# A change to a kernel

A Trainium2 kernel in raw Bass. Each change is traced through the code before it is run; then its result is given, and at the end why.

## The inputs

From the reference program:

~~~python
kernel_name = 'mk_recurrent_d2_jaxref_r8_1ae5a8'
~~~

The reference program's inputs, by name, type and shape:

~~~text
L0_attn_x: float32 [4, 1024, 256]
L0_attn_wq: float32 [256, 256]
L0_attn_wk: float32 [256, 256]
L0_attn_wv: float32 [256, 256]
L0_attn_wo: float32 [256, 256]
L0_ffn_w1: float32 [704, 256]
L0_ffn_w2: float32 [704, 256]
L0_ffn_w3: float32 [256, 704]
L1_attn_W_attn: float32 [256, 768]
L1_attn_b_attn: float32 [768]
L1_attn_W_proj: float32 [256, 256]
L1_attn_b_proj: float32 [256]
L1_ffn_w_gate: float32 [256, 1024]
L1_ffn_w_up: float32 [256, 1024]
L1_ffn_w_down: float32 [1024, 256]
~~~

## The kernel

This version passes the check below. Parts that the changes do not touch are left out, as marked.

~~~python
from contextlib import ExitStack
import concourse.bass as bass
from concourse import mybir
F32 = mybir.dt.float32
F32R = mybir.dt.float32r
BF16 = mybir.dt.bfloat16
ALU = mybir.AluOpType
ACT = mybir.ActivationFunctionType
AX = mybir.AxisListType
P = 128
BANK = 512
B, T, D = 4, 1024, 256
HEADS, DH = 16, 16
KI = D // P
TILES = T // P
HG = 4
GROUPS = HEADS // HG
HC = P // DH
VW = 32
HID = (704, 1024)
EPS_LN = 1e-5
NEG = -1e30
LOWEST = -3e38
SPLITS = 96
# ... lines 25 to 30 left out
S_QB, S_KB, S_VB, S_PB = 0, KI, 2 * KI, 2 * KI + D
S_END = 2 * KI + 2 * D
BASE = 512
# ... lines 34 to 56 left out
def ternary_weights(nc, name, raw_dram, width, out, pieces, floor, eps, count, gammas):
    with ExitStack() as ctx:
# ... lines 59 to 69 left out
        half = ctx.enter_context(nc.sbuf_tensor(f"{name}_half", [P, 2, n], F32))
# ... lines 71 to 107 left out
def layer_norm_dve(nc, dve, k, sems, bufs):
    x_loaded, bn_done, stats_done, rstd_done, xn_done, stood_alone, xn_free = sems
    x_in, xn, bn, mv, var_eps, rstd = bufs
    dve.wait_ge(x_loaded, BASE + (k + 1) * 16)
    for i in range(4):
        nc.vector.bn_stats(bn[:, i], x_in[:, i]).then_inc(bn_done, 1)
    for i in range(4):
        if i == 0:
            dve.wait_ge(bn_done, BASE + k * 4 + 4)
            dve.sem_inc(stood_alone, 1)
        nc.vector.bn_aggr(mv[:, i], bn[:, i]).then_inc(stats_done, 1)
    dve.wait_ge(stats_done, BASE + k * 5 + 4)
    nc.vector.tensor_scalar(var_eps[:], mv[:, :, 1], EPS_LN, None, ALU.add).then_inc(stats_done, 1)
    dve.wait_ge(rstd_done, BASE + k + 1)
    dve.wait_ge(xn_free[0], BASE + xn_free[1])
    for i in range(4):
        ins = nc.vector.tensor_scalar(xn[:, i], x_in[:, i], mv[:, i, 0:1], rstd[:, i:i + 1],
                                      ALU.subtract, ALU.mult)
    ins.then_inc(xn_done, 1)
def ffn_pass(nc, known, layer, x_dram, g_dram, w_up_parts, w_down_parts, gammas, consts):
    sparse = layer == 1
    NCH = 4 if sparse else 3
    BLOCKS = B * T // BANK
    BT = BANK // P
# ... lines 132 to 134 left out
    with ExitStack() as ctx:
# ... lines 136 to 138 left out
        def sem(nm):
            counts.append(semaphore(nc, known, f"ffn_{nm}"))
            return counts[-1]
        x_in = sb("x_in", [P, BT, D], F32)
        xn = sb("xn", [P, BT, D], F32)
        bn = sb("bn", [P, BT, 6], F32)
        mv = sb("mv", [P, BT, 2], F32)
        var_eps = sb("var_eps", [P, BT], F32)
        rstd = sb("rstd", [P, BT], F32)
# ... lines 148 to 160 left out
        ps_xT = ctx.enter_context(nc.psum_tensor(f"f{layer}_ps_xT", [P, KI, BANK], F32))
        ps_down = ctx.enter_context(nc.psum_tensor(f"f{layer}_ps_down", [P, 2, BANK], F32))
        x_loaded, bn_done, stats_done, rstd_done, xn_done = (
            sem("x_loaded"), sem("bn_done"), sem("stats_done"), sem("rstd_done"), sem("xn_done"))
        half_set, stood_alone = sem("half_set"), sem("stood_alone")
        turned, xT_high, xT_ready = sem("turned"), sem("xT_high"), sem("xT_ready")
# ... lines 167 to 176 left out
        def rows(v, k):
            return v[bass.ds(k, 1)].rearrange("o p i d -> p (o i) d")
# ... lines 179 to 200 left out
            def inverse_deviation(k):
                pool.wait_ge(stats_done, BASE + k * 5 + 5)
                nc.gpsimd.tensor_tensor(rstd[:], var_eps[:], minus_half[:], ALU.pow).then_inc(rstd_done, 1)
# ... lines 204 to 282 left out
        ln_sems = (x_loaded, bn_done, stats_done, rstd_done, xn_done, stood_alone)
        ln_bufs = (x_in, xn, bn, mv, var_eps, rstd)
        @block.vector
        def _(dve):
            def norm(k):
                layer_norm_dve(nc, dve, k, ln_sems + ((xT_ready, k * KI),), ln_bufs)
            def low_xT(k):
                for ki in range(KI):
                    dve.wait_ge(xT_high, BASE + k * KI + ki + 1)
                    nc.vector.tensor_tensor(xT[1][:, ki], ps_xT[:, ki], xT[0][:, ki].bitcast(F32),
                                            ALU.subtract).then_inc(xT_ready, 1)
# ... lines 294 to 353 left out
        def _(pe):
            def turn(k):
                for ki in range(KI):
                    if ki == 0:
                        pe.wait_ge(xn_done, BASE + k + 1)
                    pe.wait_ge(xT_ready, BASE + (k - 1) * KI + ki + 1)
                    for i in range(BT):
                        ins = nc.tensor.transpose(ps_xT[:, ki, i * P:(i + 1) * P], xn[:, i, ki * P:(ki + 1) * P], ident)
                    ins.then_inc(turned, 1)
            def up(k, half):
                for m in range(NCH):
# ... lines 365 to 368 left out
                    for which, taken, full in ((0, gate_taken, gate_full), (1, hid_done, up_full)):
                        pe.wait_ge(taken, BASE + n - 1)
                        out = ps_up[0:w, 2 * n_par(half, m) + which]
                        for ki in range(KI):
                            for c, (wp, xp) in enumerate(passes):
                                ins = nc.tensor.matmul(out, w_up_parts[wp][:, which, ki, half * NCH + m, 0:w],
# ... lines 375 to 377 left out
            def down(k, half):
# ... lines 379 to 382 left out
                for i in range(BT):
                    for m in range(NCH):
                        w = MEMB[half * NCH + m]
                        for c, (wp, hp) in enumerate(passes):
                            ins = nc.tensor.matmul(
# ... lines 388 to 392 left out
                ins.then_inc(down_done, 1)
            turn(0)
            up(0, 0)
            up(0, 1)
            with pe.Fori(1, BLOCKS) as k:
                turn(k)
                down(k - 1, 0)
                up(k, 0)
                down(k - 1, 1)
                up(k, 1)
            down(BLOCKS - 1, 0)
# ... lines 404 to 411 stand in the diff
PROJECT = [[("q", c, 0), ("q", c, 1), ("k", c, 0), ("k", c, 1), ("v", c, 0), ("v", c, 1)] for c in range(KI)]
NORM = [("x", u, ki) for u in range(2) for ki in range(KI)]
OUTS = [("o", 2), ("o", 3)]
TURN_SLOT, BACK_SLOT, HIGH_SLOT = 22, 26, 29
BEHIND = 16
# ... lines 417 to 423 stand in the diff
            at[g][40] = ("m", (g + 1) % GROUPS)
# ... lines 425 to 444 stand in the diff
    HT = TILES // 2
    RP = 12
    BLKS = BANK // VW
    NE, NM = 3, 3
    with ExitStack() as ctx:
        def sb(nm, shape, dt):
            return ctx.enter_context(nc.sbuf_tensor(f"a{layer}_{nm}", shape, dt))
        def ps(nm, n):
            return ctx.enter_context(nc.psum_tensor(f"a{layer}_{nm}", [P, n, BANK], F32))
        counts = []
        def sem(nm):
            counts.append(semaphore(nc, known, f"att_{nm}"))
            return counts[-1]
        x_in = sb("x_in", [P, HT, D], F32)
        bn = sb("bn", [P, HT, 6], F32)
        mv = sb("mv", [P, HT, 2], F32)
        var_eps = sb("var_eps", [P, HT], F32)
        rstd = sb("rstd", [P, HT], F32)
        minus_half = sb("minus_half", [P, HT], F32)
        xT = [sb(f"xT{i}", [P, KI, T], F32R) for i in range(2)]
        qk = sb("qk", [P, 2, BANK], F32)
        rest = sb("rest", [P, 2, BANK], F32)
        parts = sb("parts", [P, 2, 3, T], BF16)
        q_stack = sb("q_stack", [P, HEADS, T], BF16)
        k_stack = sb("k_stack", [P, HEADS, T], BF16)
        v = sb("v", [P, TILES, HEADS, VW], F32)
        max_in = sb("max_in", [P, 2, 2, HG, TILES], F32)
# ... lines 472 to 483 left out
        x_old = sb("x_old", [P, 4, D], F32)
# ... lines 485 to 490 left out
        x_loaded, bn_done, stats_done, rstd_done, xn_done = (
            sem("x_loaded"), sem("bn_done"), sem("stats_done"), sem("rstd_done"), sem("xn_done"))
        const_set, dve_set, stood_alone = sem("const_set"), sem("dve_set"), sem("stood_alone")
        small_full = sem("small_full")
        xT_high, xT_ready = sem("xT_high"), sem("xT_ready")
        qk_ready, high_done, rest_done, mid_done, low_done = (
            sem("qk_ready"), sem("high_done"), sem("rest_done"), sem("mid_done"), sem("low_done"))
        parts_stored, stack_loaded, v_ready = sem("parts_stored"), sem("stack_loaded"), sem("v_ready")
        max_full, max_taken = sem("max_full"), sem("max_taken")
        neg_step = sem("neg_step")
        max_step, max_split, maxT_ready, maxT_loaded = sem("max_step"), sem("max_split"), sem("maxT_ready"), sem("maxT_loaded")
        masked = sem("masked")
        exp_full, exp_done, pv_done = sem("exp_full"), sem("exp_done"), sem("pv_done")
# ... lines 504 to 511 stand in the diff
        x_pair = x_dram.rearrange("(k i p) d -> k p i d", i=2, p=P)
        g_pair = g_dram.rearrange("(k i p) d -> k p i d", i=2, p=P)
        out_pair = out_dram.rearrange("(k i p) d -> k p i d", i=2, p=P)
        def rows(view, k):
            return view[bass.ds(k, 1)].rearrange("o p i d -> p (o i) d")
        def pair_of(buf, i):
# ... lines 518 to 530 stand in the diff
            return group_no(b, g) * len(STEPS) + s
        def lead_tile(g, n):
            groups, tile = (1, n + LEAD) if n + LEAD < SLOTS else (2, n + LEAD - SLOTS)
            return (g + groups) // GROUPS, (g + groups) % GROUPS, tile
        def width(t, j):
            start = max(j * P, t * BANK)
            return start, (t + 1) * BANK - start
        @block.sync
        def _(sp):
            for s in counts:
                sp.sem_inc(s, BASE)
            def load_x(b, u):
                sp.wait_ge(xT_ready, BASE + (b * 2 + u) * KI)
                sp.dma_start(x_in[:], rows(x_half, b * 2 + u)).then_inc(x_loaded, 16)
            def stack(b, c):
                sp.wait_ge(low_done, BASE + (b * KI + c) * 4 + 4)
                sp.wait_ge(stack_loaded, BASE + (b * KI + c - 1) * 192)
                sp.dma_start(stack_dram[c].rearrange("q w p t -> p q w t"), parts[:]).then_inc(parts_stored, 16)
                sp.wait_ge(parts_stored, BASE + (b * KI + c + 1) * 16)
                sp.wait_ge(pv_done, BASE + step_no(b - 1, 2 * c + 1, len(STEPS) - 1) + 1)
                for s in range(SPLITS // DH):
                    for dst, w, which in ((q_stack, 0, Q_PARTS[s]), (k_stack, 1, K_PARTS[s])):
                        sp.dma_start(dst[s * DH:(s + 1) * DH, c * HC:(c + 1) * HC, :],
                                     stack_dram[c, w, which].rearrange("(h d) t -> d h t", d=DH)).then_inc(stack_loaded, 16)
            def load_max(b, g):
                if g == 0:
                    sp.wait_ge(const_set, BASE + CONSTS_SET)
                sp.wait_ge(maxT_ready, BASE + group_no(b, g) + 1)
                for h in range(HG):
# ... lines 560 to 606 stand in the diff
            def rest_of(b, c, n):
                no = (b * KI + c) * 4 + n
                w, cols = n // 2, slice((n % 2) * BANK, (n % 2 + 1) * BANK)
                pool.wait_ge(high_done, BASE + no + 1)
                pool.wait_ge(low_done, BASE + no - 1)
                nc.gpsimd.tensor_tensor(rest[:, n % 2], qk[:, n % 2], parts[:, w, 0, cols],
                                        ALU.subtract).then_inc(rest_done, 1)
            def low_part(b, c, n):
                no = (b * KI + c) * 4 + n
                w, cols = n // 2, slice((n % 2) * BANK, (n % 2 + 1) * BANK)
                pool.wait_ge(mid_done, BASE + no + 1)
                nc.gpsimd.tensor_tensor(parts[:, w, 2, cols], rest[:, n % 2], parts[:, w, 1, cols],
                                        ALU.subtract).then_inc(low_done, 1)
            zero = pool.to_reg(0.0)
            def mask(b, g, s):
                at = s * HG % RP
                pool.wait_ge(exp_done, BASE + step_no(b, g, s) * HG + HG)
# ... lines 624 to 641 left out
            def normalise(b, g, t):
                no = group_no(b, g) * 2 + t
                pool.wait_ge(inverted, BASE + no + 1)
                pool.wait_ge(turned_back, BASE + (b * KI + g // 2) * 2 + t - 1)
                nc.gpsimd.tensor_tensor(pair[:, t, :, g % 2], turned[:, :, 0:DH],
                                        inverse[:].unsqueeze(2).broadcast_to([P, BLKS, DH]),
                                        ALU.mult).then_inc(pair_done, 1)
            def low_attention(b, c, t):
                no = (b * KI + c) * 2 + t
                pool.wait_ge(attn_high, BASE + no + 1)
                cols = slice(t * BANK, (t + 1) * BANK)
                nc.gpsimd.tensor_tensor(attn[1][:, c, cols], attn_raw[:], attn[0][:, c, cols].bitcast(F32),
                                        ALU.subtract).then_inc(attn_ready, 1)
            def add(b, i):
                no = b * 4 + i
                pool.wait_ge(ends_loaded[i % 2], BASE + (b * 2 + i // 2 + 1) * 32)
                pool.wait_ge(s_done, BASE + no + 1)
                gate, new = flat(pair_of(g_in, i)), flat(pair_of(x_old, i))
# ... lines 660 to 703 stand in the diff
                act.wait_ge(small_full, BASE + small_count(sec, it, ("x", u, ki)))
                nc.scalar.activation(xT[0][:, ki, u * BANK:(u + 1) * BANK], ps_small[:, 0],
                                     ACT.Copy).then_inc(xT_high, 1)
            def take_qk(sec, it, b, what, c, u):
                n = (2 if what == "k" else 0) + u
                no = (b * KI + c) * 4 + n
                act.wait_ge(small_full, BASE + small_count(sec, it, (what, c, u)))
                act.wait_ge(rest_done, BASE + no - 1)
                scale, bias = 1.0, 0.0
                if what == "q":
                    scale = s_qscale if layer == 0 else DH ** -0.5
                if biased:
                    at = (S_QB if what == "q" else S_KB) + c
                    bias = small[:, at:at + 1]
                nc.scalar.activation(qk[:, n % 2], ps_small[:, 0], ACT.Identity, scale=scale, bias=bias).then_inc(qk_ready, 1)
# ... lines 719 to 723 left out
            def middle_part(b, c, n):
                no = (b * KI + c) * 4 + n
# ... lines 726 to 728 left out
            def take_v(sec, it, b, c, u):
# ... lines 730 to 732 left out
                dst = v[:, u * HT:(u + 1) * HT, c * HC:(c + 1) * HC, 0:DH]
                src = ps_small[:, 0].rearrange("p (i h d) -> p i h d", i=HT, d=DH)
                nc.scalar.activation(dst, src, ACT.Copy).then_inc(v_ready, 1)
            def take_max(sec, it, b, g):
                act.wait_ge(small_full, BASE + small_count(sec, it, ("m", g)))
                act.wait_ge(maxT_loaded, BASE + group_no(b, g) * 64)
                src = ps_small[0:HG * MAXROWS, 0].bitcast(BF16)
                nc.scalar.activation(maxT[:], src, ACT.Copy).then_inc(maxT_ready, 1)
            def high_attention(b, c, t):
                act.wait_ge(turned_back, BASE + (b * KI + c) * 2 + t + 1)
                act.wait_ge(s_done, BASE + b * 4)
                nc.scalar.activation(attn[0][:, c, t * BANK:(t + 1) * BANK], attn_raw[:], ACT.Copy).then_inc(attn_high, 1)
            def exponential(b, g, n):
                s, h = n // HG, n % HG
                no = step_no(b, g, s) * HG + h
                _, w = width(*STEPS[s])
# ... lines 749 to 769 stand in the diff
                    take_xT(sec, it, b, key[1], key[2])
                elif kind in "qk":
                    take_qk(sec, it, b, kind, key[1], key[2])
                elif kind == "v" and not biased:
# ... lines 774 to 797 stand in the diff
                cols = slice(u * BANK, (u + 1) * BANK)
                nc.vector.tensor_tensor(xT[1][:, ki, cols], ps_small[:, 0], xT[0][:, ki, cols].bitcast(F32),
                                        ALU.subtract).then_inc(xT_ready, 1)
            def take_v(sec, it, b, c, u):
                dve.wait_ge(small_full, BASE + small_count(sec, it, ("v", c, u)))
                dve.wait_ge(pv_done, BASE + step_no(b - 1, 2 * c + 1, len(STEPS) - 1) + 1)
                dst = v[:, u * HT:(u + 1) * HT, c * HC:(c + 1) * HC, 0:DH]
                src = ps_small[:, 0].rearrange("p (i h d) -> p i h d", i=HT, d=DH)
                for i in range(HT):
                    bias = small[:, S_VB + c * P:S_VB + (c + 1) * P].rearrange("p (h d) -> p h d", d=DH)
                    ins = nc.vector.tensor_tensor(dst[:, i], src[:, i], bias, ALU.add)
                ins.then_inc(v_ready, 1)
            def maximum(b, g, tile):
                no = group_no(b, g) * SLOTS + tile
# ... lines 812 to 832 left out
            def turn(b, g, t):
                no = group_no(b, g) * 2 + t
                dve.wait_ge(pv_done, BASE + step_no(b, g, 3 if t == 0 else 11) + 1)
                dve.wait_ge(pair_done, BASE + no)
                nc.vector.transpose(turned[:].rearrange("p k c -> p (k c)"), ps_pv[:, 0]).then_inc(pv_turned, 1)
                dve.wait_ge(pv_turned, BASE + no + 1)
                nc.vector.reciprocal(inverse[:], turned[:, :, DH]).then_inc(inverted, 1)
            def turn_back(b, c, t):
                dve.wait_ge(pair_done, BASE + group_no(b, 2 * c + 1) * 2 + t + 1)
                dve.wait_ge(attn_ready, BASE + (b * KI + c) * 2 + t)
                nc.vector.transpose(attn_raw[:], pair[:, t].rearrange("p k e d -> p (k e d)")).then_inc(turned_back, 1)
            def scale_out(sec, it, b, i):
                no = b * 4 + i
                dve.wait_ge(small_full, BASE + small_count(sec, it, ("o", i)))
                dve.wait_ge(gated, BASE + no - 1)
                out = s_scaled[:, i % 2]
                if biased:
                    bias = small[:, S_PB:S_PB + D]
                    for j in range(2):
                        ins = nc.vector.tensor_tensor(out[:, j * D:(j + 1) * D], ps_small[:, 0, j * D:(j + 1) * D],
                                                      bias, ALU.add)
                    ins.then_inc(s_done, 1)
                else:
                    nc.vector.tensor_scalar(out, ps_small[:, 0], gammas[:, 5:6], None, ALU.mult).then_inc(s_done, 1)
            def small_item(sec, it, key, b):
                kind = key[0]
                if kind == "x":
                    low_xT(sec, it, b, key[1], key[2])
                elif kind == "v" and biased:
# ... lines 862 to 907 stand in the diff
            def taken(item, b):
                kind = item[0]
                if kind == "x":
                    return xT_ready, (b * 2 + item[1]) * KI + item[2] + 1
                if kind in "qk":
                    return high_done, (b * KI + item[1]) * 4 + (2 if kind == "k" else 0) + item[2] + 1
                if kind == "v":
                    return v_ready, (b * KI + item[1]) * 2 + item[2] + 1
                if kind == "m":
                    return maxT_ready, group_no(b, item[1]) + 1
                return s_done, b * 4 + item[1] + 1
            def project(b, what, c, u):
                pe.wait_ge(xT_ready, BASE + (b + 1) * 2 * KI)
                for ki in range(KI):
                    for n, (wp, xp) in enumerate(passes):
                        ins = nc.tensor.matmul(out, w_parts[wp][:, "qk".index(what), ki, c * P:(c + 1) * P],
# ... lines 924 to 926 left out
            def values(c, u):
                for i in range(HT):
                    tile = slice((u * HT + i) * P, (u * HT + i + 1) * P)
                    for ki in range(KI):
                        for n, (wp, xp) in enumerate(passes):
                            ins = nc.tensor.matmul(out[:, i * P:(i + 1) * P], xT[xp][:, ki, tile],
# ... lines 933 to 936 left out
            def turn_x(b, u, ki):
                pe.wait_ge(xn_done, BASE + b * 2 + u + 1)
                for i in range(HT):
                    ins = nc.tensor.transpose(out[:, i * P:(i + 1) * P], x_in[:, i, ki * P:(ki + 1) * P], ident)
                ins.then_inc(small_full, 1)
            def turn_max(b, g):
                pe.wait_ge(max_split, BASE + group_no(b, g) + 1)
                to = out[0:HG * MAXROWS].bitcast(BF16)
                for i in range(TILES):
                    ins = nc.tensor.transpose(to[:, i * P:(i + 1) * P],
# ... lines 947 to 958 left out
            def small_item(item, b, before):
                for it, bb in before:
                    s, count = taken(it, bb)
                    pe.wait_ge(s, BASE + count)
                kind = item[0]
                if kind == "x":
                    turn_x(b, item[1], item[2])
                elif kind in "qk":
                    project(b, kind, item[1], item[2])
                elif kind == "v":
                    values(item[1], item[2])
                elif kind == "m":
                    turn_max(b, item[1])
                else:
                    project_out(b, item[1])
            def max_tile(b, g, tile):
                no = group_no(b, g) * SLOTS + tile
# ... lines 976 to 984 left out
            def scores(b, g, n):
# ... lines 986 to 989 left out
                no = step_no(b, g, s) * HG + h
# ... lines 991 to 993 left out
                nc.tensor.matmul(ps_exp[:, n % NE, 0:w], k_stack[:, head, j * P:(j + 1) * P],
                                 q_stack[:, head, q0:q0 + w], start=True, stop=True).then_inc(exp_full, 1)
            def weigh(b, g, s):
                t, j = STEPS[s]
                q0, w = width(t, j)
                first, last = s in (0, 4), s in (3, len(STEPS) - 1)
                if s in DIAGONAL:
                    pe.wait_ge(masked, BASE + group_no(b, g) * len(DIAGONAL) + DIAGONAL.index(s) + 1)
                else:
                    pe.wait_ge(exp_done, BASE + step_no(b, g, s) * HG + HG)
                if first:
                    pe.wait_ge(pv_turned, BASE + group_no(b, g) * 2 + t)
                    if t == 0:
                        pe.wait_ge(v_ready, BASE + (b * KI + g // 2 + 1) * 2)
                for h in range(HG):
                    ins = nc.tensor.matmul(ps_pv[h * VW:(h + 1) * VW, 0, q0 - t * BANK:q0 - t * BANK + w],
# ... lines 1010 to 1051 stand in the diff
    x1_dram = nc.dram_tensor("x_after_layer_0", [B * T, D], F32).ap()
    stack_dram = nc.dram_tensor("qk_parts", [KI, 2, 3, P, T], BF16).ap()
    with ExitStack() as ctx:
        consts = ctx.enter_context(nc.sbuf_tensor("consts", [P, C_END], F32))
        small = ctx.enter_context(nc.sbuf_tensor("small", [P, S_END], F32))
        gammas = ctx.enter_context(nc.sbuf_tensor("gammas", [P, 8], F32))
        with ExitStack() as c0:
            loaded = nc.alloc_semaphore("consts_loaded")
# ... lines 1060 to 1062 left out
            def _(sp):
                sp.dma_start(consts[:], consts_dram).then_inc(loaded, 16)
                sp.dma_start(small[:], small_dram).then_inc(loaded, 16)
            @block.vector
            def _(dve):
# ... lines 1068 to 1149 left out
    def rows(a):
        return np.ascontiguousarray(a.reshape(P, -1))
# ... lines 1152 to 1173 left out
~~~

## The check

Each version is built for the chip and then run in the instruction-level simulator with its race detector on. The run must end, and the outputs must be finite and agree with the reference within bounds. A version can fail by a data race, a semaphore race, a deadlock, NaN or inf, wrong values, a read of memory that it has not written, or a refusal by the build. The simulator fills memory that was never written with NaN and refuses most reads of bytes that still belong to an earlier tile.

## Change 1, to the kernel above

~~~diff
--- before.py
+++ after.py
@@ -404,8 +404,13 @@
             down(BLOCKS - 1, 1)
 SLOTS = 48
 LEAD = 12
-NORM_SLOTS = (1, 13)
-CONSTS_SET = 5
+LN_WORK = {(0, 33): ("aggregate", 0, 0), (1, 24): ("aggregate", 1, 0)}
+for _i in range(4):
+    LN_WORK[0, 20 + 3 * _i] = ("statistics", 0, _i)
+    LN_WORK[0, 38 + 2 * _i] = ("norm", 0, _i)
+    LN_WORK[1, 12 + 3 * _i] = ("statistics", 1, _i)
+    LN_WORK[1, 28 + 2 * _i] = ("norm", 1, _i)
+CONSTS_SET = 4
 STEPS = [(0, j) for j in (0, 3, 1, 2)] + [(1, j) for j in (0, 7, 1, 6, 2, 5, 3, 4)]
 DIAGONAL = [s for s, (t, j) in enumerate(STEPS) if j * P >= t * BANK]
 PIECES = [(0, 0), (4, 0), (1, 0), (5, 0), (2, 0), (6, 0), (4, 1), (7, 0), (5, 1), (3, 0), (6, 1), (7, 1)]
@@ -417,7 +422,8 @@
 WEIGH_LAG = 6
 SPLIT_MAX_SLOT = 36
 PART_SLOTS = ((4, 7, 10, 13), (5, 8, 13, 15))
-def small_work(last):
+def small_work(kind):
+    last = kind == "last"
     at = [dict() for _ in range(GROUPS)]
     for g in range(GROUPS):
         if g < GROUPS - 1 or not last:
@@ -425,20 +431,23 @@
     for n, item in enumerate(PROJECT[1]):
         at[0][1 + 3 * n] = item
     at[GROUPS - 1].update({36: ("o", 0), 45: ("o", 1)})
+    if kind != "first":
+        at[0].update({20: ("o", 2), 26: ("o", 3)})
     if not last:
         for n, item in enumerate(NORM):
-            at[1][(8, 11, 30, 34)[n]] = item
+            at[1][(2, 5, 37, 43)[n]] = item
         for n, item in enumerate(PROJECT[0]):
             at[2][(1, 4, 9, 11, 14, 17)[n]] = item
     return at
 def is_ahead(item):
     return item[0] == "x" or (item[0] in "qkv" and item[1] == 0) or item == ("m", 0)
-def order_of(last):
-    at = small_work(last)
-    seq = [at[g][n] for g in range(GROUPS) for n in sorted(at[g])]
-    return seq + OUTS
-FIRST = NORM + PROJECT[0] + [("m", 0)]
-PER = len(order_of(False))
+def owner(item, b):
+    return b + 1 if is_ahead(item) else b - 1 if item in OUTS else b
+def order_of(kind):
+    at = small_work(kind)
+    return [at[g][n] for g in range(GROUPS) for n in sorted(at[g])]
+BEFORE = NORM + PROJECT[0] + [("m", 0)]
+PER = len(order_of("body"))
 def attention_pass(nc, known, layer, x_dram, g_dram, out_dram, stack_dram, w_parts, w_out_parts, gammas, consts, small, s_qscale):
     biased = layer == 1
     passes = [(0, 0), (0, 1)] + ([(1, 0)] if len(w_parts) == 2 else [])
@@ -504,8 +513,8 @@
         pv_turned, inverted, pair_done, turned_back = sem("pv_turned"), sem("inverted"), sem("pair_done"), sem("turned_back")
         attn_high, attn_ready = sem("attn_high"), sem("attn_ready")
         ends_loaded = [sem("ends_loaded_even"), sem("ends_loaded_odd")]
-        s_done, gated, x_added, out_stored = (
-            sem("s_done"), sem("gated"), sem("x_added"), sem("out_stored"))
+        out_stored = [sem("out_stored_even"), sem("out_stored_odd")]
+        s_done, gated, x_added = sem("s_done"), sem("gated"), sem("x_added")
         block = ctx.enter_context(nc.Block())
         ident = consts[:, C_IDENT:C_IDENT + P]
         x_half = x_dram.rearrange("(k i p) d -> k p i d", i=HT, p=P)
@@ -518,13 +527,19 @@
             return buf[:, 2 * (i % 2):2 * (i % 2) + 2]
         def flat(ap):
             return ap.rearrange("p i d -> p (i d)")
-        first_at = {key: n for n, key in enumerate(FIRST)}
-        body_at = {key: n for n, key in enumerate(order_of(False))}
-        last_at = {key: n for n, key in enumerate(order_of(True))}
-        def small_count(section, it, key):
-            if section == "first":
-                return first_at[key] + 1
-            return len(FIRST) + it * PER + (last_at if section == "last" else body_at)[key] + 1
+        order = {"before": BEFORE, "first": order_of("first"), "body": order_of("body"),
+                 "last": order_of("last"), "behind": OUTS}
+        def small_count(kind, it, key):
+            n = order[kind].index(key) + 1
+            if kind == "before":
+                return n
+            n = n + len(BEFORE)
+            if kind == "first":
+                return n
+            n = n + len(order["first"])
+            if kind == "behind":
+                return n + (B - 2) * PER + len(order["last"])
+            return n + (it - 1) * PER
         def group_no(b, g):
             return b * GROUPS + g
         def step_no(b, g, s):
@@ -560,47 +575,51 @@
                     sp.dma_start(q_stack[MAX_AT:P, g * HG + h, :],
                                  maxT[h * MAXROWS:(h + 1) * MAXROWS, :]).then_inc(maxT_loaded, 16)
             def load_ends(b, i):
-                sp.wait_ge(out_stored, BASE + (b * 4 + i - 1) * 16)
+                sp.wait_ge(out_stored[i % 2], BASE + (b * 2 + i // 2) * 16)
                 sp.dma_start(pair_of(x_old, i), rows(x_pair, b * 4 + i)).then_inc(ends_loaded[i % 2], 16)
                 sp.dma_start(pair_of(g_in, i), rows(g_pair, b * 4 + i)).then_inc(ends_loaded[i % 2], 16)
             def store_ends(b, i):
                 sp.wait_ge(x_added, BASE + b * 4 + i + 1)
-                sp.dma_start(rows(out_pair, b * 4 + i), pair_of(x_old, i)).then_inc(out_stored, 16)
-            def sequence(b, more):
+                sp.dma_start(rows(out_pair, b * 4 + i), pair_of(x_old, i)).then_inc(out_stored[i % 2], 16)
+            def sequence(b, kind):
+                more = kind != "last"
+                if more:
+                    load_x(b + 1, 0)
                 stack(b, 1)
+                if kind != "first":
+                    store_ends(b - 1, 2)
+                    store_ends(b - 1, 3)
                 load_ends(b, 0)
                 load_ends(b, 1)
                 load_max(b, 1)
                 if more:
-                    load_x(b + 1, 0)
                     load_x(b + 1, 1)
                 load_max(b, 2)
                 if more:
                     stack(b + 1, 0)
                 load_max(b, 3)
+                store_ends(b, 0)
                 if more:
                     load_max(b + 1, 0)
-                for i in range(4):
-                    store_ends(b, i)
-                    if i < 2:
-                        load_ends(b, i + 2)
+                store_ends(b, 1)
+                load_ends(b, 2)
+                load_ends(b, 3)
             load_x(0, 0)
             load_x(0, 1)
             stack(0, 0)
             load_max(0, 0)
-            with sp.Fori(0, B - 1) as b:
-                sequence(b, True)
-            sequence(B - 1, False)
-            sp.wait_ge(out_stored, BASE + B * 64)
+            sequence(0, "first")
+            with sp.Fori(1, B - 1) as b:
+                sequence(b, "body")
+            sequence(B - 1, "last")
+            store_ends(B - 1, 2)
+            store_ends(B - 1, 3)
+            sp.wait_ge(out_stored[0], BASE + B * 32)
+            sp.wait_ge(out_stored[1], BASE + B * 32)
         @block.gpsimd
         def _(pool):
             nc.gpsimd.memset(minus_half[:], -0.5).then_inc(const_set, 1)
-            nc.gpsimd.memset(max_in[:], LOWEST).then_inc(const_set, 1)
-            nc.gpsimd.memset(v[:], 1.0).then_inc(const_set, 1)
-            pool.wait_ge(const_set, BASE + CONSTS_SET - 2)
-            nc.gpsimd.memset(q_stack[SPLITS:P], 0.0).then_inc(const_set, 1)
-            nc.gpsimd.memset(k_stack[SPLITS:P], 1.0).then_inc(const_set, 1)
-            pool.wait_ge(const_set, BASE + CONSTS_SET)
+            pool.wait_ge(const_set, BASE + 1)
             def inverse_deviation(b, u):
                 pool.wait_ge(stats_done, BASE + (b * 2 + u) * 5 + 5)
                 nc.gpsimd.tensor_tensor(rstd[:], var_eps[:], minus_half[:], ALU.pow).then_inc(rstd_done, 1)
@@ -660,44 +679,53 @@
                 nc.gpsimd.tensor_tensor(gate, s_scaled[:, i % 2], gate, ALU.mult).then_inc(gated, 1)
                 pool.wait_ge(gated, BASE + no + 1)
                 nc.gpsimd.tensor_tensor(new, gate, new, ALU.add).then_inc(x_added, 1)
-            def sequence(b, last):
-                at = small_work(last)
+            def sequence(b, kind):
+                at, last = small_work(kind), kind == "last"
                 for g in range(GROUPS):
+                    bg, gg = (b, g - 1) if g else (b - 1, GROUPS - 1)
                     for n in range(SLOTS):
-                        if not last and g == 1 and n in NORM_SLOTS:
-                            inverse_deviation(b + 1, NORM_SLOTS.index(n))
+                        item = at[g].get(n, ("",))
+                        if not last and LN_WORK.get((g, n), ("",))[0] == "aggregate":
+                            inverse_deviation(b + 1, LN_WORK[g, n][1])
                         if n == TURN_SLOT:
                             normalise(b, g, 0)
-                        if n == TURN_SLOT - BEHIND and g:
-                            normalise(b, g - 1, 1)
-                        if n in at[g] and at[g][n][0] in "qk":
-                            kind, c, u = at[g][n]
-                            rest_of(b + 1 - c, c, (2 if kind == "k" else 0) + u)
+                        if n == TURN_SLOT - BEHIND and (g or kind != "first"):
+                            normalise(bg, gg, 1)
+                        if item[0] in ("q", "k"):
+                            what, c, u = item
+                            rest_of(b + 1 - c, c, (2 if what == "k" else 0) + u)
                         if g in (0, 2) and n in PART_SLOTS[g // 2] and not (g == 2 and last):
                             low_part(b + g // 2, 1 - g // 2, PART_SLOTS[g // 2].index(n))
                         if n == HIGH_SLOT and g % 2:
                             low_attention(b, g // 2, 0)
-                        if n == HIGH_SLOT - BEHIND and g == 2:
-                            low_attention(b, 0, 1)
+                        if n == HIGH_SLOT - BEHIND and (g == 2 or (g == 0 and kind != "first")):
+                            low_attention(bg, gg // 2, 1)
                         if n == SPLIT_MAX_SLOT and not (last and g == GROUPS - 1):
                             split_max(b + (g + 1) // GROUPS, (g + 1) % GROUPS)
-                        if n in at[g] and at[g][n][0] == "o":
-                            add(b, at[g][n][1])
+                        if item[0] == "o":
+                            add(owner(item, b), item[1])
                         if n % HG == HG - 1 and n // HG in DIAGONAL:
                             mask(b, g, n // HG)
-                normalise(b, GROUPS - 1, 1)
-                low_attention(b, 1, 1)
-                for _, i in OUTS:
-                    add(b, i)
             inverse_deviation(0, 0)
+            nc.gpsimd.memset(v[:], 1.0).then_inc(const_set, 1)
             inverse_deviation(0, 1)
+            pool.wait_ge(const_set, BASE + 2)
+            pool.wait_ge(rstd_done, BASE + 2)
+            nc.gpsimd.memset(q_stack[SPLITS:P], 0.0).then_inc(const_set, 1)
+            nc.gpsimd.memset(k_stack[SPLITS:P], 1.0).then_inc(const_set, 1)
+            pool.wait_ge(const_set, BASE + CONSTS_SET)
             for n in range(4):
                 rest_of(0, 0, n)
                 low_part(0, 0, n)
             split_max(0, 0)
-            with pool.Fori(0, B - 1) as b:
-                sequence(b, False)
-            sequence(B - 1, True)
+            sequence(0, "first")
+            with pool.Fori(1, B - 1) as b:
+                sequence(b, "body")
+            sequence(B - 1, "last")
+            normalise(B - 1, GROUPS - 1, 1)
+            low_attention(B - 1, 1, 1)
+            for _, i in OUTS:
+                add(B - 1, i)
         @block.scalar
         def _(act):
             def take_xT(sec, it, b, u, ki):
@@ -749,21 +777,22 @@
                 act.wait_ge(exp_full, BASE + no + 1)
                 act.wait_ge(pv_done, BASE + step_no(b, g, s) + 1 - RP // HG)
                 nc.scalar.activation(probs[:, n % RP, 0:w], ps_exp[:, n % NE, 0:w], ACT.Exp).then_inc(exp_done, 1)
-            def sequence(sec, b, last):
-                more = not last
-                at = small_work(last)
+            def sequence(b, kind):
+                at, last = small_work(kind), kind == "last"
                 for g in range(GROUPS):
                     for n in range(SLOTS):
                         if n in at[g]:
-                            small_item(sec, b, at[g][n], b + 1 if is_ahead(at[g][n]) else b)
+                            small_item(kind, b, at[g][n], owner(at[g][n], b))
                         if g in (0, 2) and n in PART_SLOTS[g // 2] and not (g == 2 and last):
                             middle_part(b + g // 2, 1 - g // 2, PART_SLOTS[g // 2].index(n))
                         exponential(b, g, n)
                         if n == HIGH_SLOT and g % 2:
                             high_attention(b, g // 2, 0)
-                        if n == HIGH_SLOT - BEHIND and g == 2:
-                            high_attention(b, 0, 1)
-                high_attention(b, 1, 1)
+                        if n == HIGH_SLOT - BEHIND:
+                            if g == 2:
+                                high_attention(b, 0, 1)
+                            elif g == 0 and kind != "first":
+                                high_attention(b - 1, 1, 1)
             def small_item(sec, it, key, b):
                 kind = key[0]
                 if kind == "x":
@@ -774,24 +803,41 @@
                     take_v(sec, it, b, key[1], key[2])
                 elif kind == "m":
                     take_max(sec, it, b, key[1])
-            for key in FIRST:
-                small_item("first", 0, key, 0)
+            for key in BEFORE:
+                small_item("before", 0, key, 0)
                 if key[0] in "qk":
                     middle_part(0, 0, (2 if key[0] == "k" else 0) + key[2])
-            with act.Fori(0, B - 1) as b:
-                sequence("body", b, False)
-            sequence("last", B - 1, True)
+            sequence(0, "first")
+            with act.Fori(1, B - 1) as b:
+                sequence(b, "body")
+            sequence(B - 1, "last")
+            high_attention(B - 1, 1, 1)
         @block.vector
         def _(dve):
             nc.vector.memset(mask_add[:, 0:BANK - P], 0.0).then_inc(dve_set, 1)
             nc.vector.tensor_copy(mask_add[:, BANK - P:BANK], consts[:, C_MAXMASK:C_MAXMASK + P]).then_inc(dve_set, 1)
             nc.vector.tensor_copy(ident_b[:], ident).then_inc(dve_set, 1)
-            dve.wait_ge(const_set, BASE + CONSTS_SET)
-            ln_sems = (x_loaded, bn_done, stats_done, rstd_done, xn_done, stood_alone)
-            ln_bufs = (x_in, x_in, bn, mv, var_eps, rstd)
-            def norm(b, u):
-                free = (xT_ready, (b * 2 + u) * KI)
-                layer_norm_dve(nc, dve, b * 2 + u, ln_sems + (free,), ln_bufs)
+            nc.vector.memset(max_in[:], LOWEST).then_inc(dve_set, 1)
+            dve.wait_ge(dve_set, BASE + 4)
+            def statistics(b, u, i):
+                if i == 0:
+                    dve.wait_ge(x_loaded, BASE + (b * 2 + u + 1) * 16)
+                nc.vector.bn_stats(bn[:, i], x_in[:, i]).then_inc(bn_done, 1)
+            def aggregate(b, u):
+                no = b * 2 + u
+                dve.wait_ge(bn_done, BASE + no * 4 + 4)
+                dve.sem_inc(stood_alone, 1)
+                for i in range(HT):
+                    nc.vector.bn_aggr(mv[:, i], bn[:, i]).then_inc(stats_done, 1)
+                dve.wait_ge(stats_done, BASE + no * 5 + 4)
+                nc.vector.tensor_scalar(var_eps[:], mv[:, :, 1], EPS_LN, None, ALU.add).then_inc(stats_done, 1)
+            def norm(b, u, i):
+                if i == 0:
+                    dve.wait_ge(rstd_done, BASE + b * 2 + u + 1)
+                ins = nc.vector.tensor_scalar(x_in[:, i], x_in[:, i], mv[:, i, 0:1], rstd[:, i:i + 1],
+                                              ALU.subtract, ALU.mult)
+                if i == HT - 1:
+                    ins.then_inc(xn_done, 1)
             def low_xT(sec, it, b, u, ki):
                 no = (b * 2 + u) * KI + ki
                 dve.wait_ge(xT_high, BASE + no + 1)
@@ -862,46 +908,58 @@
                     take_v(sec, it, b, key[1], key[2])
                 elif kind == "o":
                     scale_out(sec, it, b, key[1])
-            def sequence(sec, b, last):
-                at = small_work(last)
+            def sequence(b, kind):
+                at, last = small_work(kind), kind == "last"
                 for g in range(GROUPS):
+                    bg, gg = (b, g - 1) if g else (b - 1, GROUPS - 1)
                     for n in range(SLOTS):
-                        if not last and g == 1 and n in NORM_SLOTS:
-                            norm(b + 1, NORM_SLOTS.index(n))
                         if n in at[g]:
-                            small_item(sec, b, at[g][n], b + 1 if is_ahead(at[g][n]) else b)
+                            small_item(kind, b, at[g][n], owner(at[g][n], b))
+                        if not last and (g, n) in LN_WORK:
+                            what, u, i = LN_WORK[g, n]
+                            if what == "statistics":
+                                statistics(b + 1, u, i)
+                            elif what == "aggregate":
+                                aggregate(b + 1, u)
+                            else:
+                                norm(b + 1, u, i)
                         if n == TURN_SLOT:
                             turn(b, g, 0)
                         if n == BACK_SLOT and g % 2:
                             turn_back(b, g // 2, 0)
-                        if n == TURN_SLOT - BEHIND and g:
-                            turn(b, g - 1, 1)
-                        if n == BACK_SLOT - BEHIND and g == 2:
-                            turn_back(b, 0, 1)
+                        if n == TURN_SLOT - BEHIND and (g or kind != "first"):
+                            turn(bg, gg, 1)
+                        if n == BACK_SLOT - BEHIND and (g == 2 or (g == 0 and kind != "first")):
+                            turn_back(bg, gg // 2, 1)
                         ahead, mg, tile = lead_tile(g, n)
                         if last and ahead:
                             continue
                         maximum(b + ahead, mg, tile)
                         if tile == SLOTS - 1:
                             negate_max(b + ahead, mg)
-                turn(b, GROUPS - 1, 1)
-                turn_back(b, 1, 1)
-                for _, i in OUTS:
-                    scale_out(sec, b, b, i)
             for u in range(2):
-                norm(0, u)
+                for i in range(HT):
+                    statistics(0, u, i)
+                aggregate(0, u)
+                for i in range(HT):
+                    norm(0, u, i)
                 for ki in range(KI):
-                    low_xT("first", 0, 0, u, ki)
+                    low_xT("before", 0, 0, u, ki)
             for key in PROJECT[0]:
-                small_item("first", 0, key, 0)
+                small_item("before", 0, key, 0)
             for tile in range(SLOTS):
                 maximum(0, 0, tile)
             negate_max(0, 0)
             for tile in range(LEAD):
                 maximum(0, 1, tile)
-            with dve.Fori(0, B - 1) as b:
-                sequence("body", b, False)
-            sequence("last", B - 1, True)
+            sequence(0, "first")
+            with dve.Fori(1, B - 1) as b:
+                sequence(b, "body")
+            sequence(B - 1, "last")
+            turn(B - 1, GROUPS - 1, 1)
+            turn_back(B - 1, 1, 1)
+            for _, i in OUTS:
+                scale_out("behind", B - 1, B - 1, i)
         @block.tensor
         def _(pe):
             out = ps_small[:, 0]
@@ -1010,42 +1068,48 @@
                                            v[:, j, g * HG + h], probs[:, (s * HG + h) % RP, 0:w],
                                            start=first, stop=last)
                 ins.then_inc(pv_done, 1)
-            def sequence(b, last):
-                at = small_work(last)
-                before = [(("o", 3), b - 1), (("m", 0), b)]
+            def sequence(b, kind):
+                at, last = small_work(kind), kind == "last"
+                before = [(("m", 0), b)]
                 for g in range(GROUPS):
                     for n in range(SLOTS):
                         if n in at[g]:
                             item = at[g][n]
-                            bb = b + 1 if is_ahead(item) else b
-                            small_item(item, bb, before)
-                            before = [(item, bb)]
+                            small_item(item, owner(item, b), before)
+                            before = [(item, owner(item, b))]
                         scores(b, g, n)
                         behind = n - WEIGH_LAG - (HG - 1)
-                        if behind % HG == 0 and (behind >= 0 or g):
-                            weigh(b, g if behind >= 0 else g - 1, behind // HG % len(STEPS))
+                        if behind % HG == 0:
+                            if behind >= 0:
+                                weigh(b, g, behind // HG)
+                            elif g:
+                                weigh(b, g - 1, len(STEPS) + behind // HG)
+                            elif kind != "first":
+                                weigh(b - 1, GROUPS - 1, len(STEPS) + behind // HG)
                         ahead, mg, tile = lead_tile(g, n)
                         if not (last and ahead):
                             max_tile(b + ahead, mg, tile)
-                for n in range(WEIGH_LAG // HG, -1, -1):
-                    weigh(b, GROUPS - 1, len(STEPS) - 1 - n)
-                for item in OUTS:
-                    small_item(item, b, before)
-                    before = [(item, b)]
-            pe.wait_ge(dve_set, BASE + 3)
-            pe.wait_ge(const_set, BASE + CONSTS_SET)
+            pe.wait_ge(dve_set, BASE + 4)
             before = []
-            for item in FIRST[:-1]:
+            for item in BEFORE[:-1]:
                 small_item(item, 0, before)
                 before = [(item, 0)]
+            pe.wait_ge(const_set, BASE + CONSTS_SET)
             for tile in range(SLOTS):
                 max_tile(0, 0, tile)
-            small_item(FIRST[-1], 0, before)
+            small_item(BEFORE[-1], 0, before)
             for tile in range(LEAD):
                 max_tile(0, 1, tile)
-            with pe.Fori(0, B - 1) as b:
-                sequence(b, False)
-            sequence(B - 1, True)
+            sequence(0, "first")
+            with pe.Fori(1, B - 1) as b:
+                sequence(b, "body")
+            sequence(B - 1, "last")
+            for n in range(WEIGH_LAG // HG, -1, -1):
+                weigh(B - 1, GROUPS - 1, len(STEPS) - 1 - n)
+            before = [(("o", 1), B - 1)]
+            for item in OUTS:
+                small_item(item, B - 1, before)
+                before = [(item, B - 1)]
 def build(nc, x, consts_dram, small_dram, a0_w, a0_wo, f0_up, f0_down, a1_w, a1_wo, f1_up, f1_down, out):
     known = {}
     g_dram = nc.dram_tensor("gate", [B * T, D], F32).ap()
~~~

### Trace

1. The diff in order.
- Constants: `NORM_SLOTS` gives way to `LN_WORK`; `CONSTS_SET` goes from 5 to 4.
- `small_work`, `owner`, `order_of`: three kinds; `("o",2)`, `("o",3)` of b-1 move to group 0, slots 20 and 26; x items move to (1: 2, 5, 37, 43).
- `out_stored` becomes an even/odd pair; `small_count` is rebuilt.
- SP: `load_x(b+1,0)` comes first; stores of pairs 2 and 3 slip into the next batch.
- Pool: `max_in` memset leaves, `v`/`q_stack`/`k_stack` memsets move later; tail work slips into the next group 0.
- ACT and DVE: same slip; layer norm split into `statistics`, `aggregate`, `norm`; `dve_set` reaches 4.
- PE: `before` is only `("m",0)`; the const wait moves; the last two weighs slip.

2. Counts in `small_count`. B=4 gives first (b=0), bodies b=1,2, last b=3. Body keys are unique: six c=1 projections, o2, o3, m1, four x, m2, six c=0 projections, m3, o0, m0, o1. For body b=2 the base is len(BEFORE)+len(first)+PER; for last it is +2·PER; "behind" adds (B-2)·PER+len(last). All match PE order. Slots 20, 26 do not meet 1..16 or 40; 37, 40, 43 are distinct.

3. Lagged weighs. `behind = n-9`: n=1 gives -8, so `len-2`; n=5 gives -4, so `len-1`. The final loop runs n=1,0 for the same two. ACT at (0,0) needs pv_done through step len-3 of the previous group, issued at n=45; at (0,4) it needs len-2, issued at n=1. First weigh of the new group at n=9 waits `pv_turned`, supplied by DVE `turn(bg,gg,1)` at n=6, which needs the weigh at n=5. No cycle there.

4. Tail of b-1 in group 0 of b: turn 6, normalise 6, turn_back 10, high_attention and low_attention 13, o2 at 20, o3 at 26. Does the next batch overwrite `attn` early? `high_attention(b,0,0)` at (1,29) waits `s_done, BASE + b*4`, which o3 supplies at 26. `attn_raw` reuse waits `attn_ready`, `s_scaled` reuse waits `gated`.

5. Layer norm. Removed wait: `xn_free`. Since `norm` writes `x_in` in place, the old readers are PE transposes. `load_x` waits `xT_ready, BASE + (b*2+u)*KI`, and `statistics` at i=0 waits `x_loaded`, so that wait was already implied. `bn` reuse: `aggregate` waits `stats_done` +4 before its tensor_scalar. `mv` reuse by u=1: x_loaded for u=1 follows xT_ready for u=0, which follows xn_done. `var_eps` reuse follows the rstd_done wait in `norm`. Pool's rewrite of `rstd` follows stats_done, later than those norms. The pointer scalars `mv` and `rstd` are read behind semaphore waits.

6. Timing of the same work: u=0 norm ends (0,44), turn_x at (1,2); low_xT at (1,5) frees x_in; `load_x(b+1,1)` stands after `load_max(b,1)`, whose maxT_ready comes at (0,40). Statistics u=1 start at (1,12), norm ends at 34, turn_x 37. Pool's `inverse_deviation` sits at the aggregate slots and needs only DVE work before it. The new xT is written only after the c=1 projections of b end at (0,16). No cycle.

7. SP order. `stack(b,1)` needs low_done (slot 13) and pv_done of b-1 (slot 5); its use starts at (0,36). `store_ends(b-1,2/3)` wait Pool adds at 20 and 26. `load_ends(b,0)` wants out_stored even 2b·16, exactly the stores issued so far; `load_ends(b,2)` wants (2b+1)·16. One store per parity is in flight. The end waits for B·32=128 per parity: 8 stores of 16. `store_ends(b,0)` before `load_max(b+1,0)`: o0 at (3,36) precedes m0 at (3,40), needing nothing later.

8. Constants. DVE no longer waits for const_set; `max_in` is now its own memset, closed by `dve.wait_ge(dve_set, BASE + 4)`. Could Pool's memset of `v` hit a `take_v` write, now that PE waits const_set only after `BEFORE[:-1]`? ACT's `take_qk` for n=3 waits `rest_done` of 2; Pool issues `rest_of` only after `pool.wait_ge(const_set, BASE + CONSTS_SET)`. ACT's v write comes later on ACT. For the biased layer DVE's write follows small_full of v, which PE issues after high_done of k1, so the memset precedes it. `q_stack`/`k_stack` rows 96..127 precede max_tile by PE's moved wait, and `load_max` by its own. Four increments match 4.

9. PE's `before`. At the start of body b=1, the previous item on `ps_small` is not m0 but `("o",1)` of b-1, at (3,45), after m0 at 40. Then `project` at (0,1) overwrites ps_small without the s_done wait. Could DVE's `scale_out(b-1,1)` still be reading? `xT_ready` in project is long met, so it orders nothing here.

10. Follow other PE waits between (3,45) and (0,1). PE issues max_tiles at slots 45, 46, 47 and 0; call the first X, so slot 0 issues X+3. `NM = 3`; eight banks hold one small, three exp, one pv, three max. Tile X+3 reuses X's bank, so it must follow `max_taken` for X. In DVE's slot 45, `small_item` (scale_out) stands before `maximum` X, and VectorE is strict FIFO by the Trainium skill. Hence s_done work precedes max_tile at (0,0), which precedes project at (0,1). The wait inside `max_tile` is left out, but a three-bank ring cannot be safe with a looser one. Lead tiles run on across the batch: slot 45 gives tile 9 of group 1 of the next batch, consecutive numbers.

11. Other edges of `before`: first starts after m0, correct; last starts after o1 of b=2, covered likewise; the final OUTS start with `("o",1), B-1`, correct. Within a sequence each item waits the one before.

12. Legality: the DVE memset of `max_in` is fp32 SBUF, no new PSUM use by Pool. Tuple test `item[0] in ("q","k")` avoids the empty string matching.

13. Weighing: the riskiest access is project's write of ps_small at (0,1) against scale_out of o1, closed by the max ring (`max_taken`, NM = 3) rather than by `before`; its exact line is unseen. No deadlock or wrong count was found. The forecast is a pass.

Verdict before the run: it passes the check (chance of passing: 80 in 100).

### Result

The version passed the check.

## Why change 1 passed

A near version failed with a semaphore race:

~~~text
SemaphoreRace: SP (I-1201) waits for semaphore $192 att_out_stored >= 528, which can be met by SP (I-1191) (incremented it to 528) and also by SP (I-1199) (incremented it to 544): on hardware the wait may pass after either.
~~~

From that version to this one:

~~~diff
--- before.py
+++ after.py
@@ -514,6 +514,6 @@
         attn_high, attn_ready = sem("attn_high"), sem("attn_ready")
         ends_loaded = [sem("ends_loaded_even"), sem("ends_loaded_odd")]
-        s_done, gated, x_added, out_stored = (
-            sem("s_done"), sem("gated"), sem("x_added"), sem("out_stored"))
+        out_stored = [sem("out_stored_even"), sem("out_stored_odd")]
+        s_done, gated, x_added = sem("s_done"), sem("gated"), sem("x_added")
         block = ctx.enter_context(nc.Block())
         ident = consts[:, C_IDENT:C_IDENT + P]
@@ -576,10 +576,10 @@
                                  maxT[h * MAXROWS:(h + 1) * MAXROWS, :]).then_inc(maxT_loaded, 16)
             def load_ends(b, i):
-                sp.wait_ge(out_stored, BASE + (b * 4 + i - 1) * 16)
+                sp.wait_ge(out_stored[i % 2], BASE + (b * 2 + i // 2) * 16)
                 sp.dma_start(pair_of(x_old, i), rows(x_pair, b * 4 + i)).then_inc(ends_loaded[i % 2], 16)
                 sp.dma_start(pair_of(g_in, i), rows(g_pair, b * 4 + i)).then_inc(ends_loaded[i % 2], 16)
             def store_ends(b, i):
                 sp.wait_ge(x_added, BASE + b * 4 + i + 1)
-                sp.dma_start(rows(out_pair, b * 4 + i), pair_of(x_old, i)).then_inc(out_stored, 16)
+                sp.dma_start(rows(out_pair, b * 4 + i), pair_of(x_old, i)).then_inc(out_stored[i % 2], 16)
             def sequence(b, kind):
                 more = kind != "last"
@@ -615,5 +615,6 @@
             store_ends(B - 1, 2)
             store_ends(B - 1, 3)
-            sp.wait_ge(out_stored, BASE + B * 64)
+            sp.wait_ge(out_stored[0], BASE + B * 32)
+            sp.wait_ge(out_stored[1], BASE + B * 32)
         @block.gpsimd
         def _(pool):
~~~

The easiest place to break was the reuse of `x_old` across output stores. SP now issues `store_ends(b, 0)`, then `store_ends(b, 1)`, then `load_ends(b, 2)`, so two stores can be in flight when the load waits.

The near version kept one semaphore and waited `BASE + (b * 4 + i - 1) * 16`. For b=0, i=2 that is 528, the value in the message. The message gives ids only, but the counter starts at 512 and each store adds 16, so in SP's order the two are `store_ends(0, 0)` (to 528) and `store_ends(0, 1)` (to 544). The wait could pass on the wrong store's increments while pair 0 was still being read from `x_old`.

In the earlier passing kernel the loop put `load_ends(b, 2)` between stores 0 and 1, so only one of that batch's stores had been issued at that wait, and `load_ends(b, 1)` had already waited for all the stores of earlier batches.

Now `out_stored[i % 2]` with `(b * 2 + i // 2) * 16` asks for exactly the same-parity stores issued so far: 528 needs the single even store. Each load waits before the next store of its parity, so one per parity is in flight. The closing waits want 8 stores of 16, 128, on each.

The rule comes from the message (different increments can meet the wait); the Trainium skill's DMA engine page states the same hazard for two DMAs in flight on one semaphore.

The trace in hindsight. The forecast was right. Step 7 decided it: it recounted `2b·16`, `(2b+1)·16` and 128, and noted one store per parity in flight. With a semaphore per parity that is one store in flight per semaphore, which the near version, with the same store order on one semaphore, lacked. It did not state that a shared counter would race under the new store order.

Step 10 rested on the left-out wait in `max_tile` and on a bank split partly left out. The pass shows that the checker found no race between `project` and `scale_out`, but does not show that `max_taken` is the line that orders them. The other orderings traced also met no complaint in the simulator; a chip run is not run.

To carry over. When DMA stores are moved so that two are issued before a wait on their shared semaphore, recount the increments that can be in flight at that wait; a semaphore per buffer half, with the count of that half's stores, keeps the wait exact.
